# A change to a kernel

A Trainium2 kernel in raw Bass. Each change is traced through the code before it is run; then its result is given, and at the end why.

## The inputs

The reference program's inputs, by name, type and shape:

~~~text
x: float32 [8, 112, 256]
ctx_1024: float32 [8, 375, 256]
mask_1xSxS2_ik0: int32 [1, 112, 375]
mask_BxSxS2_ik1: int32 [8, 112, 375]
g_xattn: float32 [4]
g_ffn: float32 [4]
L0_xattn_qkv_w: float32 [768, 256]
L0_xattn_qkv_b: float32 [768]
L0_xattn_sa_out_w: float32 [256, 256]
L0_xattn_sa_out_b: float32 [256]
L0_xattn_in_proj_w: float32 [768, 256]
L0_xattn_in_proj_b: float32 [768]
L0_xattn_mha_out_w: float32 [256, 256]
L0_xattn_mha_out_b: float32 [256]
L0_xattn_lin1_w: float32 [1024, 256]
L0_xattn_lin1_b: float32 [1024]
L0_xattn_lin2_w: float32 [256, 1024]
L0_xattn_lin2_b: float32 [256]
L0_xattn_ln1_g: float32 [256]
L0_xattn_ln1_b: float32 [256]
L0_xattn_ln2_g: float32 [256]
L0_xattn_ln2_b: float32 [256]
L0_xattn_ln3_g: float32 [256]
L0_xattn_ln3_b: float32 [256]
L0_ffn_W_r: float32 [256, 256]
L0_ffn_W_k: float32 [256, 256]
L0_ffn_W_v: float32 [256, 256]
L0_ffn_mu_r: float32 [256]
L0_ffn_mu_k: float32 [256]
L1_xattn_Wq: float32 [256, 128]
L1_xattn_bq: float32 [128]
L1_xattn_Wk: float32 [256, 128]
L1_xattn_bk: float32 [128]
L1_xattn_Wv: float32 [256, 128]
L1_xattn_bv: float32 [128]
L1_xattn_Wo: float32 [128, 256]
L1_xattn_bo: float32 [256]
L1_ffn_gate_w: float32 [16, 256]
L1_ffn_Wg: float32 [16, 512, 256]
L1_ffn_Wu: float32 [16, 512, 256]
L1_ffn_Wd: float32 [16, 256, 512]
L1_ffn_Ws_g: float32 [512, 256]
L1_ffn_Ws_u: float32 [512, 256]
L1_ffn_Ws_d: float32 [256, 512]
L2_xattn_Wq: float32 [256, 256]
L2_xattn_bq: float32 [256]
L2_xattn_Wk: float32 [256, 256]
L2_xattn_bk: float32 [256]
L2_xattn_Wv: float32 [256, 256]
L2_xattn_bv: float32 [256]
L2_xattn_Wo: float32 [256, 256]
L2_xattn_bo: float32 [256]
L2_ffn_ln1_w: float32 [2, 256]
L2_ffn_ln1_b: float32 [2, 256]
L2_ffn_ln2_w: float32 [2, 256]
L2_ffn_ln2_b: float32 [2, 256]
L2_ffn_wq: float32 [2, 256, 256]
L2_ffn_wk: float32 [2, 256, 256]
L2_ffn_wv: float32 [2, 256, 256]
L2_ffn_wo: float32 [2, 256, 256]
L2_ffn_bq: float32 [2, 256]
L2_ffn_bk: float32 [2, 256]
L2_ffn_bv: float32 [2, 256]
L2_ffn_bo: float32 [2, 256]
L2_ffn_gate_w: float32 [2, 256, 8]
L2_ffn_gate_b: float32 [2, 8]
L2_ffn_e_w1: float32 [2, 8, 256, 1024]
L2_ffn_e_b1: float32 [2, 8, 1024]
L2_ffn_e_w2: float32 [2, 8, 1024, 256]
L2_ffn_e_b2: float32 [2, 8, 256]
L3_xattn_w_q: float32 [256, 1024]
L3_xattn_w_k: float32 [256, 1024]
L3_xattn_w_v: float32 [256, 1024]
L3_xattn_w_o: float32 [1024, 256]
L3_ffn_w_gate: float32 [1024, 256]
L3_ffn_w_up: float32 [1024, 256]
L3_ffn_w_down: float32 [256, 1024]
~~~

## The kernel

This version passes the check below. Parts that the changes do not touch are left out, as marked.

~~~python
from contextlib import ExitStack
import numpy as np
import concourse.bass as bass
from concourse import mybir
F32 = mybir.dt.float32
BF16 = mybir.dt.bfloat16
I32 = mybir.dt.int32
U32 = mybir.dt.uint32
ALU = mybir.AluOpType
ACT = mybir.ActivationFunctionType
AX_X = mybir.AxisListType.X
B, T, C = 8, 112, 256
S2 = 375
P = 128
KC = C // P
LANES = 4
ITERS = B // LANES
# ... lines 18 to 34 left out
ROUND = 1.5 * 2.0 ** 23
# ... lines 36 to 41 left out
class Signal:
    def __init__(self, sem, base, times, lanes):
        self.sem, self.base, self.times, self.lanes = sem, base, times, lanes
    def at(self, it, r=0, j=0):
        return self.sem, it * (self.times * self.lanes) + (self.base + r * self.lanes + j + 1)
ONCE = ("rinv_ready", "rinv_spread", "rinv_out", "rinv_T", "o_T", "probs_turned", "probs_T", "probs_rest_T",
        "probs_used")
def phase_signals(known, make, turns, one, lanes, times):
    signals = {}
    for name, n in times.items():
# ... lines 52 to 56 left out
        sem, base = known[name]
# ... lines 58 to 60 left out
class Attention:
    def __init__(self, tiles, heads, d, keys, key_tiles, wq, wk, wv, bq=None, bk=None, bv=None,
# ... lines 63 to 69 left out
        self.group = 2 if self.whole_pairs else 1
        self.steps = heads // self.group
        self.stay = 2 if self.paired and not self.whole_pairs else 1
        self.wq, self.wk, self.wv, self.bq, self.bk, self.bv = wq, wk, wv, bq, bk, bv
        self.mask, self.guard, self.scale = mask, guard, float(d) ** -0.5
# ... lines 75 to 77 left out
    def rows(self, s, j):
        n = self.strip_of(s, j)
        return slice(n * self.strip, (n + 1) * self.strip)
# ... lines 81 to 85 left out
def flamingo(nc, A, out):
    ctx = ExitStack()
    with ctx:
        def sb(name, shape, dt=F32):
            return ctx.enter_context(nc.sbuf_tensor(name, shape, dt))
# ... lines 91 to 93 left out
        def phase(turns, one=(), lanes=LANES, **times):
            return phase_signals(known, make, turns, one, lanes, times)
# ... lines 96 to 117 left out
        rowmin = sb("rowmin", [T, LANES, 4])
        rowsum = sb("rowsum", [T, LANES, 8])
        rinv = sb("rinv", [T, LANES, 8])
        parity = sb("head_parity", [P, 2])
        parity_q = sb("head_parity_scaled", [P, 2])
        parity_row = sb("column_parity", [P, 2, P])
        omu = sb("one_minus_mu", [P, 4])
        norm0 = sb("norm_columns_l0", [P, 4, KC])
        normf = sb("norm_columns_f", [P, 8, KC])
        one_col = sb("one_column", [P, 1])
        zero_col = sb("zero_column", [P, 1])
        iota8 = sb("expert_number", [T, E2])
        gate_b = sb("moe_gate_bias", [T, 2, E2])
        cw = sb("moe_weight", [T, B, TOP2])
        gsm = sb("gate_small", [T, 8, LANES, E2])
        gix = sb("gate_index", [T, LANES, E2], U32)
        ids = sb("seq_experts", [T, B, TOP2], I32)
        b1q = sb("moe_b1", [P, SEQ_SLOTS, FF // P])
        tok_slot = sb("token_slots", [T, PAIRS], U32)
        tok_ids = sb("chunk_experts", [1, MAX_TURNS * TOK_SLOTS + 1], I32)
# ... lines 138 to 143 stand in the diff
        region1 = sb("region1", [P, 8720])
        stream = sb("stream", [P, 8192])
        LB = 4864
        arena = sb("arena", [P, LANES * LB])
        at = {"n": 0}
        def cut(region, words, dt=F32):
            n = at["n"]
            at["n"] = n + words
            ap = region[:, n:n + words]
            return ap if dt == F32 else ap.bitcast(dt)
        def three(ap, k):
            return ap.rearrange("p (k n) -> p k n", k=k)
        w_sv, w_so = three(cut(region0, 512), 2), three(cut(region0, 512), 2)
        w_q0, w_k0, w_v0, w_o0 = (three(cut(region0, 512), 2) for _ in range(4))
        w_l1, w_l2 = three(cut(region0, 2048), 2), three(cut(region0, 2048), 8)
        w_r, w_k, w_v = (three(cut(region0, 512), 2) for _ in range(3))
        w_q1, w_k1, w_v1 = (three(cut(region0, 256), 2) for _ in range(3))
        w_o1 = three(cut(region0, 256), 1)
        assert at["n"] <= 9728
# ... lines 163 to 229 left out
        h_rows = [[w[0:T, :] for w in wide], [stream[0:T, n + j * FF:n + (j + 1) * FF] for j in range(LANES)]]
# ... lines 231 to 235 left out
        tinies = [tiny, three(arena[0:T, off["w"] + 1024:off["w"] + 1024 + 20 * LANES], 20)]
# ... lines 237 to 248 left out
        before = arena[0:T, LB + n:LB + n + T]
# ... lines 250 to 278 left out
        NORM_A, NORM_B, NORM_A2, NORM_B2 = range(4)
        def f_norms(l):
            return (0, 2, 4, 5) if l == 0 else (0, 1, 2, 3)
        def norm_counts(n, of_x=1):
            m = n - of_x
            return dict(stats_done=m, var_ready=m, veps_ready=2 * m, rstd_ready=2 * m, normed=n)
# ... lines 285 to 340 left out
        UNITS = 2 * LANES
        X_MAX_AT, X_ROUND_AT, H_MAX_AT = (0, 10), (4, 15), ((8, 9, 14, 19), (20, 21, 22, 23))
        p_l3f = phase(ITERS, one + ("tiny_done",), normed=1, rows_step=3, tiny_done=10, rounded=1,
                      quantized=2, turned=1, xq_ready=1, g_u_out=2, g_relu=2, g_sq=2, h_part=2,
                      q2_turned=1, q2T_ready=1, proj_out=1, x_added=1)
        (s_const, s_wl0, s_wl1, s_wl3, s_rows2, s_wf1, s_raw3, s_x, s_set, s_half,
# ... lines 347 to 370 left out
        def x_stats(v, u, group, ready=None):
            for j in range(LANES):
                if ready is not None:
                    wait_first(v, *ready(j))
                v.bn_stats(x_sums[:, j, :], x_at(group, j)).then_inc(s_xst, 1)
# ... lines 376 to 378 left out
            turn_of = bass.ds(group * LANES, LANES)
            wait_first(v, s_xvar, u * LANES + LANES)
            v.tensor_copy(x_mean[:, turn_of], x_mv[:, :, 0])
            v.tensor_scalar(x_veps[:, turn_of], x_mv[:, :, 1], EPS, None, ALU.add).then_inc(s_xveps, 1)
        def x_rstds(g, u, group):
            turn_of = bass.ds(group * LANES, LANES)
            wait_first(g, s_xveps, u + 1)
            g.tensor_tensor(x_rstd[:, turn_of], x_veps[:, turn_of], minus_half[0:T, :], ALU.pow).then_inc(s_xrstd, 1)
        def x_norm(v, k, p, it, dst):
            wait_first(v, s_xrstd, it + (use[k] + 1))
            for j in range(LANES):
                b = it * LANES + j
                v.tensor_scalar(dst(j), x_at(it, j), x_mean[:, bass.ds(b, 1)], x_rstd[:, bass.ds(b, 1)],
                                ALU.subtract, ALU.mult).then_inc(p["normed"].sem, 1)
        def x_stats_ahead(v, k, p, it):
            x_stats(v, it + (use[k] + 1), (ITERS - 1) - it, lambda j: p["x_added"].at(it - 1, 0, j))
        def norm_stats(v, p, it, r, src, ready=None):
# ... lines 396 to 403 left out
        def norm_rstd(g, p, it, r):
            for h in range(2):
                wait_first(g, *p["var_ready"].at(it, r, 2 * h + 1))
                of = slice(2 * h, 2 * h + 2)
                g.tensor_scalar(veps[:, of], mv[:, of, 1], EPS, None, ALU.add).then_inc(p["veps_ready"].sem, 1)
                g.wait_ge(*p["veps_ready"].at(it, 2 * r + h))
                g.tensor_tensor(rstd[:, of], veps[:, of], minus_half[0:T, of], ALU.pow).then_inc(p["rstd_ready"].sem, 1)
        def norm_apply(v, p, it, r, src, dst):
            for j in range(LANES):
                if j % 2 == 0:
                    v.wait_ge(*p["rstd_ready"].at(it, 2 * r + j // 2))
                v.tensor_scalar(dst(j), src(j), mv[:, j, 0:1], rstd[:, j:j + 1], ALU.subtract,
                                ALU.mult).then_inc(p["normed"].sem, 1)
# ... lines 417 to 419 left out
        def turn(pe, p, it, r, rn, src, idle=0, free=None):
            keep_busy(pe, bank_t[3], idle)
            for j in range(LANES):
                if free is not None:
                    pe.wait_ge(*free(j))
                pe.wait_ge(*p["normed"].at(it, rn, j))
                for c in range(KC):
                    last = pe.transpose(bank_t[j][:, c * T:(c + 1) * T], src[j][:, c * P:(c + 1) * P],
                                        ident[0:T, 0:T])
                last.then_inc(p["turned"].sem, 1)
# ... lines 430 to 433 left out
        def keep_turned_affine(act, p, it, r, g, b):
            for j in range(LANES):
                act.wait_ge(*p["turned"].at(it, r, j))
                for c in range(KC):
                    last = act.activation(xT[j][:, c, :], bank_t[j][:, c * T:(c + 1) * T], ACT.Identity,
                                          bias=b[:, c:c + 1], scale=g[:, c:c + 1])
# ... lines 440 to 442 left out
        def keep_second(act, p, it, g, b):
            for j in range(LANES):
                act.wait_ge(*p["turned"].at(it, 1, 3 if j == 2 else j))
                for c in range(KC):
                    last = act.activation(h2w[j][:, it, c * T:(c + 1) * T], turned_second(j, c), ACT.Identity,
                                          bias=b[:, c:c + 1], scale=g[:, c:c + 1])
# ... lines 449 to 458 left out
        def attend_tensor(pe, a, p, it, rx, keys_of, keys_ready, onto=None):
            def keys_queries(m, j):
                f = slice(m * P, (m + 1) * P)
# ... lines 462 to 471 left out
            def values_of(m, j):
                f = slice(m * P, (m + 1) * P)
# ... lines 474 to 476 left out
                for t in range(a.key_tiles):
                    ks = slice(t * a.key_w, (t + 1) * a.key_w)
# ... lines 479 to 481 left out
            def scores_of(r):
                m, s = r // a.steps, r % a.steps
                for j in range(LANES):
# ... lines 485 to 494 left out
                    pe.matmul(bank_s[j][0:T, 0:a.group * a.keys], lhs, rhs, start=True, stop=True)\
                        .then_inc(p["scores"].sem, 1)
            def turn_probs(r):
# ... lines 498 to 505 left out
                for j in range(LANES):
                    pe.wait_ge(*p["probs"].at(it, r, j))
                    for i in range(a.group * a.key_tiles):
# ... lines 509 to 512 left out
            def outputs_of(r):
# ... lines 514 to 520 left out
                n = a.group * a.key_tiles
                for first in range(0, LANES, a.strips):
                    for i in range(n):
                        for j in range(first, min(first + a.strips, LANES)):
# ... lines 525 to 583 left out
        def attend_vector(v, a, p, it, between=None):
            def keep_q(m, j):
                ps, b = bank_s[j][:, Q_AT:Q_AT + T], None if a.bq is None else col(a.bq, m)
                if a.whole_pairs:
                    v.wait_ge(*p["kq_out"].at(it, m, j))
                    for e in range(2):
                        v.tensor_scalar(split[j][:, e, :], bank_s[j][:, 0:T], col(a.bk, m), parity[:, e:e + 1],
                                        ALU.add, ALU.mult)
                else:
                    v.wait_ge(*p["k_ready"].at(it, m, j))
                if b is None:
                    last = v.tensor_scalar(qT[j][:, 0, :], ps, -a.scale, None, ALU.mult)
                elif a.paired and not a.whole_pairs:
                    for e in range(2):
                        last = v.tensor_scalar(split[j][:, e, :], ps, b, a.q_rows[:, e:e + 1], ALU.add, ALU.mult)
                else:
                    last = v.tensor_scalar(qT[j][:, 0, :], ps, b, -a.scale, ALU.add, ALU.mult)
                last.then_inc(p["q_ready"].sem, 1)
            def keep_v(m, j):
# ... lines 603 to 607 left out
                else:
                    bv = a.bv[0:a.key_w, m * P:(m + 1) * P].unsqueeze(1).broadcast_to([a.key_w, a.key_tiles, P])
                    last = v.tensor_tensor(vd, vs, bv, ALU.add)
                last.then_inc(p["v_ready"].sem, 1)
            def mask_and_min(r):
                if r >= 2:
                    wait_first(v, *p["probs_turned"].at(it, r - 2))
                for j in range(LANES):
                    wait_first(v, *p["scores"].at(it, r, j))
                    for i in range(a.group):
                        ks, n = slice(i * a.keys, (i + 1) * a.keys), r % 2 * 2 + i
                        last = nc.vector.tensor_tensor_reduce(
                            out=a.masked(r, j)[0:T, ks], in0=bank_s[j][0:T, ks], in1=a.mask(j), scale=1.0,
                            scalar=3.0e38, op0=ALU.add, op1=ALU.min, accum_out=rowmin[:, j, n:n + 1])
# ... lines 622 to 677 left out
        def attend_scalar(act, a, p, it):
            def keep_k(m, j):
# ... lines 680 to 684 left out
                else:
                    last = act.activation(kT[j][:, 0:a.keys], bank_s[j][:, 0:a.keys], ACT.Identity,
                                          bias=col(a.bk, m))
                last.then_inc(p["k_ready"].sem, 1)
            def exps(r, j):
                act.wait_ge(*p["rowmin_ready"].at(it, r, j))
                for i in range(a.group):
                    ks, h, n = slice(i * a.keys, (i + 1) * a.keys), a.head(r % a.steps, j, i), r % 2 * 2 + i
                    e = a.masked(r, j)[0:T, ks]
                    last = act.activation(e, e, ACT.Exp, bias=rowmin[:, j, n:n + 1], scale=-1.0,
# ... lines 695 to 732 left out
        def attend_gpsimd(g, a, p, it, between=None):
# ... lines 734 to 756 left out
        def project_out(pe, p, it, r, w, ready, onto=False, stop=True):
# ... lines 758 to 766 left out
        def add_gated(v, p, it, src, gate, ready):
            for j in range(LANES):
                v.wait_ge(*ready(j))
                v.scalar_tensor_tensor(x_at(it, j), src(j), gates[0:T, gate:gate + 1], x_at(it, j), ALU.mult,
                                       ALU.add).then_inc(p["x_added"].sem, 1)
# ... lines 772 to 806 left out
        end = {k: (v.sem, v.base + n) for k, (v, n) in {
            "l0x": (p_l0x["x_added"], B), "l0f": (p_l0f["x_added"], B), "l1x": (p_l1x["x_added"], B),
            "sh": (p_sh["added"], B), "l2x": (p_l2x["x_added"], B), "l3x": (p_l3x["x_added"], B),
            "l3f": (p_l3f["x_added"], B), "f0": (p_f[0]["acc_ready"], B), "f1": (p_f[1]["acc_ready"], B),
# ... lines 811 to 813 left out
        def _(sp):
# ... lines 815 to 933 left out
                    if n == 2:
                        sp.wait_ge(*p_f[1]["g_out"].at(ITERS - 1, 0, LANES - 1))
                    if n >= SEQ_SLOTS:
                        sp.wait_ge(*p_m[1]["e_out"].at(0, n - SEQ_SLOTS))
                    if 2 <= n < SEQ_SLOTS:
                        sp.wait_ge(s_qw[n - 1], 48)
                    seq_expert(it, r)
            for j in range(LANES):
                context("l3", 0, j, p_m[1]["gu_out"].at(0, 2 * (SEQ_ITEMS + TOP2 * (j + 1)) - 1))
            for j in range(LANES):
                context("l3", 1, j, p_l3x["v_out"].at(0, a3.tiles - 1, j))
            for it in range(ITERS):
                for j in range(LANES):
                    sp.wait_ge(*p_l3f["x_added"].at(it, 0, j))
                    b = it * LANES + j
                    load(out[b], X[:, b, :], s_out)
            sp.wait_ge(s_out, 16 * B)
        @block.gpsimd
        def _(g):
# ... lines 953 to 959 stand in the diff
                        x_rstds(g, it + (use[name] + 1), (ITERS - 1) - it)
                    for r in range(before):
                        norm_rstd(g, p, it, r)
                    if a is not None:
                        attend_gpsimd(g, a, p, it)
                    for r in range(before, before + after):
                        norm_rstd(g, p, it, r)
            x_rstds(g, use["l0x"], 0)
            for it in range(ITERS):
                p = p_l0x
                x_rstds(g, it + (use["l0x"] + 1), (ITERS - 1) - it)
                norm_rstd(g, p, it, 0)
                g.wait_ge(s_const, 16 * 5)
                for n, name in enumerate(("ln3_g", "ln3_b")):
                    g.tensor_scalar(made[:, n, :], row(name), gates[0:T, 0:1], None, ALU.mult)                        .then_inc(p["rows_made"].sem, 1)
                g.tensor_tensor(made[:, 2, :], row("ln2_b"), row("lin2_b"), ALU.add).then_inc(p["rows_made"].sem, 1)
                g.wait_ge(*p["rows_made"].at(it, 2))
                for j in range(LANES):
                    g.tensor_tensor(x_at(it, j), x_at(it, j), made[:, 1, :], ALU.add).then_inc(p["x_shifted"].sem, 1)
                attend_gpsimd(g, a0, p, it)
                norm_rstd(g, p, it, 1)
                for j in range(LANES):
                    g.wait_ge(*p["normed"].at(it, 2, j))
                    g.tensor_tensor(xa[j], xn[j], row("ln2_g"), ALU.mult).then_inc(p["residual"].sem, 1)
                for j in range(LANES):
                    g.wait_ge(*p["residual"].at(it, 0, j))
                    g.tensor_tensor(xa[j], xa[j], made[:, 2, :], ALU.add).then_inc(p["residual"].sem, 1)
                norm_rstd(g, p, it, 2)
            chain(p_l0f, 0, name="l0f")
            chain(p_l1x, 0, a1, name="l1x")
            x_rstds(g, use["rt"] + 1, 1)
# ... lines 991 to 997 stand in the diff
                g.wait_ge(s_half, n + 1)
                g.tensor_tensor(b, a, x_mv[:, :, 1], ALU.mult).then_inc(s_half, 1)
                g.wait_ge(s_half, n + 2)
                g.tensor_scalar(a, b, EPS, None, ALU.add).then_inc(s_half, 1)
                g.wait_ge(s_half, n + 3)
                g.tensor_tensor(b, a, minus_half[0:T, :], ALU.pow).then_inc(s_half, 1)
                g.wait_ge(s_half, n + 4)
                g.tensor_tensor(tiny[:, 16 + group, :], b, x_rstd[:, of], ALU.mult).then_inc(s_half, 1)
            p = p_l2x
            x_rstds(g, use["l2x"] + 1, 1)
            attend_gpsimd(g, a2, p, 0)
            x_rstds(g, use["l2x"] + 2, 0)
            rstds_twice(0)
            attend_gpsimd(g, a2, p, 1)
            x_rstds(g, use["f0"] + 1, 1)
            rstds_twice(1)
            p = p_f[0]
            for it in range(ITERS):
                attend_gpsimd(g, af[0], p, it)
# ... lines 1017 to 1019 left out
            g.wait_ge(*p["normed"].at(0, f_norms(0)[NORM_B2], LANES - 1))
# ... lines 1021 to 1058 left out
            norm_rstd(g, p, 0, NORM_A)
# ... lines 1060 to 1065 left out
            for i in range(3):
                g.tensor_scalar(raw3[i], raw3[i], wabs[:, 2, i:i + 1], ROUND, ALU.mult, ALU.add).then_inc(s_tern, 1)
            for i in range(3):
                g.wait_ge(s_tern, i + 1)
                g.tensor_scalar(raw3[i], raw3[i], -ROUND, 1.0, ALU.add, ALU.min).then_inc(s_tern, 1)
# ... lines 1071 to 1079 left out
        def _(act):
# ... lines 1081 to 1090 left out
            for it in range(ITERS):
# ... lines 1092 to 1097 left out
                for j in range(LANES):
                    act.wait_ge(*p["hid"].at(it, 0, j))
                    for m in range(0, 4):
                        last = act.activation(OT[j][:, m, :], bank_s[j][:, m * T:(m + 1) * T], ACT.Relu,
                                              bias=col("lin1_b", m))
                    last.then_inc(p["hid_a"].sem, 1)
            for it in range(ITERS):
                p = p_l0f
                for h in range(2):
                    act.wait_ge(*p["turned"].at(it, 0, 2 * h + 1))
                    for i in range(4):
                        last = act.activation(pair_of(h, off["e"] + i * T + 1, T - 1),
                                              psum[:, 4 + 2 * h:6 + 2 * h, i % 2 * T:i % 2 * T + T - 1], ACT.Identity,
                                              scale=omu[:, i:i + 1])
# ... lines 1112 to 1122 left out
            for it in range(ITERS):
# ... lines 1124 to 1129 left out
                for j in range(LANES):
                    act.wait_ge(*p["lmax"].at(it, 0, j))
                    act.activation(score[:, it * LANES + j, :], bank_s[j][0:T, 0:E1], ACT.Exp,
                                   bias=rsc[:, 0, j:j + 1], accum_out=rsc[:, 1, j:j + 1]).then_inc(p["lexp"].sem, 1)
# ... lines 1134 to 1175 left out
            def seq_gelu(n):
                if n >= 2:
                    act.wait_ge(*p_m[1]["e_out"].at(0, n - 2))
                for m in range(8):
                    if m % 4 == 0:
                        act.wait_ge(*p_m[1]["gu_out"].at(0, 2 * n + m // 4))
                    last = act.activation(seq_hid(n % 2)[:, m * T:(m + 1) * T],
                                          bank[n % 2 * 2 + m // 4][:, m % 4 * T:(m % 4 + 1) * T],
                                          ACT.Gelu, bias=b1q[:, n % SEQ_SLOTS, m:m + 1])
                    if m % 4 == 3:
                        last.then_inc(p_m[1]["e_gelu"].sem, 1)
            for l in range(2):
                p = p_f[l]
                first2 = f_norms(l)[NORM_A2]
                for it in range(ITERS):
# ... lines 1191 to 1198 left out
                    for j in range(LANES):
                        wait_first(act, *p["normed"].at(0, first2 + it, j))
# ... lines 1201 to 1217 left out
                with act.Fori(0, turns) as it:
                    for r in range(TOK_SLOTS):
                        if r >= 2:
                            act.wait_ge(*p_m[0]["tok_y_out"].at(it, r - 2))
                        for m in range(8):
                            if m % 4 == 0:
                                act.wait_ge(*p_m[0]["tok_h_out"].at(it, 2 * r + m // 4))
                            last = act.activation(tok_hid[r % 2][:, m * P:(m + 1) * P],
                                                  bank[r % 2 * 2 + m // 4][:, m % 4 * P:(m % 4 + 1) * P],
                                                  ACT.Gelu, bias=b1q[:, r, m:m + 1])
                            if m % 4 == 3:
                                last.then_inc(p_m[0]["tok_gelu"].sem, 1)
            for it in range(ITERS):
                keep_turned(act, p_l3x, it, 0)
                attend_scalar(act, a3, p_l3x, it)
            p = p_l3f
            def relu_of(u):
                act.wait_ge(*p["g_u_out"].at(0, 0, u))
                act.activation(ga[u % 4], gate_bank[u % 3][0:T, :], ACT.Relu).then_inc(p["g_relu"].sem, 1)
# ... lines 1237 to 1242 stand in the diff
                    square_of(u - 1)
# ... lines 1244 to 1250 stand in the diff
            pe.wait_ge(s_set, 2)
            for e in range(2):
                last = pe.matmul(bank[0][:, e * P:(e + 1) * P], parity[:, e:e + 1].broadcast_to([P, P]), ident[:, :],
                                 start=True, stop=True)
            last.then_inc(s_wsum, 1)
            pe.wait_ge(s_wl0, 16 * 3)
            for m in range(KC):
                for c in range(KC):
                    last = pe.transpose(bank[1][:, (m * KC + c) * P:(m * KC + c + 1) * P], w_sv[:, c, m * P:(m + 1) * P],
                                        ident[:, :])
            last.then_inc(s_fold, 1)
            pe.wait_ge(s_folded, 2)
            for c in range(KC):
                for m in range(KC):
                    pe.matmul(bank[2][:, c * C:(c + 1) * C], sv_T[:, m * KC + c, :], w_so[:, m, :], start=(m == 0),
                              stop=False)
                last = pe.matmul(bank[2][:, c * C + c * P:c * C + (c + 1) * P], ident[:, :], ident[:, :], start=False,
                                 stop=True)
            last.then_inc(s_fold, 1)
# ... lines 1270 to 1281 left out
            pe.wait_ge(s_half, 3)
            turn_rows_of(bank[1], (ROWS.index("ln1_g"), ROWS.index("ln1_b"), ROWS.index("ln2_g"), ROWS.index("ln2_b")))
            for it in range(ITERS):
                p = p_l0x
                turn(pe, p, it, 0, 0, xn, 8)
# ... lines 1287 to 1295 left out
                turn(pe, p, it, 1, 1, xn, 14)
# ... lines 1297 to 1301 left out
                turn(pe, p, it, 2, 2, xn, 14)
# ... lines 1303 to 1311 left out
            for it in range(ITERS):
                p = p_l0f
                turn(pe, p, it, 0, 0, xn, 8)
# ... lines 1315 to 1325 left out
            for it in range(ITERS):
                p = p_l1x
                turn(pe, p, it, 0, 0, xn, 8)
# ... lines 1329 to 1333 left out
            for it in range(ITERS):
                for j in range(LANES):
                    pe.wait_ge(*p["normed"].at(it, 0, j))
# ... lines 1337 to 1412 left out
            for it in range(ITERS):
                p = p_l2x
                turn(pe, p, it, 0, 0, xn, 5)
# ... lines 1416 to 1454 left out
                pe.wait_ge(*p["e_gelu"].at(0, 2 * n + 1))
                matmuls(pe, bank[4 + n % 2][0:T, 0:C],
                        [(seq_hid(n % 2)[:, m * T:(m + 1) * T], w2[:, m, :]) for m in range(8)])\
                    .then_inc(p["e_out"].sem, 1)
            def turn_second(it):
                p = p_f[1]
                keep_busy(pe, bank_t[3], 14)
                for j in range(LANES):
                    pe.wait_ge(*p["normed"].at(0, NORM_A2 + it, j))
                    for c in range(KC):
                        last = pe.matmul(bank[7][:, j * KC + c:j * KC + c + 1], xn[j][:, c * P:(c + 1) * P],
                                         tiny[:, 14, 0:1], start=True, stop=True)
                last.then_inc(p["hmean_sum"].sem, 1)
                for j in range(LANES):
                    for c in range(KC):
                        last = pe.transpose(turned_second(j, c), xn[j][:, c * P:(c + 1) * P], ident[0:T, 0:T])
                    last.then_inc(p["turned"].sem, 1)
            for l in range(2):
                p, first, at_norm = p_f[l], (xn, y), f_norms(l)
# ... lines 1474 to 1480 stand in the diff
                                  lambda j: add_on(pe, j, row2(l, "bo"), more=accs[j][:, it, :]))
                    project_out(pe, p, it, 0, w_f[l][3], lambda j: p["o_T"].at(it, af[l].tiles - 1), onto=True)
                    if l == 1:
                        turn_second(it)
                        pe.wait_ge(*p["hmean_ready"].at(it))
                        for j in range(LANES):
                            last = matmuls(pe, bank[7][0:T, 256 + j * E2:256 + (j + 1) * E2],
                                           [(hmean[:, 1, j, c:c + 1].broadcast_to([P, T]), w_f[1][4][:, c, :])
                                            for c in range(KC)])
                        last.then_inc(p["g_out"].sem, LANES)
                        continue
                    turn(pe, p, it, 1, (at_norm[NORM_A2 + it]) - it * p["normed"].times, [h[:, it, :] for h in hrow], 14)
                    for j in range(LANES):
                        pe.wait_ge(*p["xT_ready"].at(it, 1, j))
                        matmuls(pe, bank_t[j][0:T, 2 * T:2 * T + E2],
                                [(xT[j][:, c, :], w_f[l][4][:, c, :]) for c in range(KC)]).then_inc(p["g_out"].sem, 1)
                pe.wait_ge(*p["acc_kept"].at(1, 0, LANES - 1))
                if l == 1:
                    items = ITERS * SEQ_ITEMS
# ... lines 1500 to 1570 left out
                pe.wait_ge(s_half, 3)
# ... lines 1572 to 1574 left out
            def turn_quantized(it):
                p = p_l3f
# ... lines 1577 to 1585 left out
            for it in range(ITERS):
                p = p_l3x
                turn(pe, p, it, 0, 0, xn if it else [a[:, 0, :] for a in accs], 12 if it else 0,
# ... lines 1589 to 1593 left out
            p = p_l3f
            def gate_up_of(u):
                it, j, h = u // UNITS, u % UNITS // 2, u % 2
# ... lines 1597 to 1623 left out
            for u in range(UNITS):
# ... lines 1625 to 1628 left out
            for u in range(UNITS, UNITS + 3):
                gate_up_of(u)
            turn_hidden(0, 0)
            gate_up_of(UNITS + 3)
            gate_up_of(UNITS + 4)
            down_of(0, 0)
            turn_hidden(0, 1)
            gate_up_of(UNITS + 5)
            gate_up_of(UNITS + 6)
            down_of(0, 1)
            turn_hidden(0, 2)
            gate_up_of(UNITS + 7)
# ... lines 1641 to 1643 left out
            pe.wait_ge(*p["h_part"].at(0, 0, UNITS + 5))
# ... lines 1645 to 1651 left out
        def _(v):
# ... lines 1653 to 1655 left out
            v.tensor_scalar(omu[:, :], col("mu_r", 0, 4), -1.0, 1.0, ALU.mult, ALU.add).then_inc(s_set, 1)
            v.tensor_reduce(parity[:, :], col("head_rows", 0, 8).rearrange("p (n k) -> p k n", k=2), AX_X, ALU.add)\
                .then_inc(s_set, 1)
            v.wait_ge(s_half, 3)
            v.wait_ge(s_set, 2)
            v.tensor_scalar(parity_q[:, :], parity[:, :], -a2.scale, None, ALU.mult).then_inc(s_set, 1)
# ... lines 1662 to 1665 left out
            for it in range(ITERS):
# ... lines 1667 to 1674 left out
                for j in range(LANES):
                    v.wait_ge(*p["hid"].at(it, 0, j))
                    for m in range(4, 8):
                        last = v.tensor_scalar(OT[j][:, m, :], bank_t[j][:, (m - 4) * T:(m - 3) * T],
                                               col("lin1_b", m), 0.0, ALU.add, ALU.max)
                    last.then_inc(p["hid_b"].sem, 1)
                def sums_of(h):
                    for j in range(2 * h, 2 * h + 2):
                        v.wait_ge(*p["proj_out"].at(it, 2, j))
                        v.wait_ge(*p["residual"].at(it, 1, j))
                        v.tensor_tensor(y[j], bank_s[j][0:T, 0:C], xa[j], ALU.add).then_inc(p["summed"].sem, 1)
# ... lines 1686 to 1690 left out
                def scaled_of(h):
                    for j in range(2 * h, 2 * h + 2):
                        v.wait_ge(*p["var_ready"].at(it, 2, j))
                        v.scalar_tensor_tensor(y[j], y[j], mv[:, j, 0:1], made[:, 0, :], ALU.subtract,
                                               ALU.mult).then_inc(p["normed"].sem, 1)
                def added_of(h):
                    v.wait_ge(*p["rstd_ready"].at(it, 4 + h))
                    for j in range(2 * h, 2 * h + 2):
                        v.wait_ge(*p["normed"].at(it, 3, j))
                        v.wait_ge(*p["x_shifted"].at(it, 0, j))
                        v.scalar_tensor_tensor(x_at(it, j), y[j], rstd[:, j:j + 1], x_at(it, j), ALU.mult,
                                               ALU.add).then_inc(p["x_added"].sem, 1)
# ... lines 1703 to 1712 left out
            for it in range(ITERS):
# ... lines 1714 to 1716 left out
                for h in range(2):
                    v.wait_ge(*p["mixed_prev"].at(it, h))
                    for i in range(4):
                        last = v.scalar_tensor_tensor(
                            pair_of(h, (off["q"] if i < 2 else off["p"]) + i % 2 * T, T),
                            psum[:, 4 + 2 * h:6 + 2 * h, i % 2 * T:(i % 2 + 1) * T], col("mu_r", i),
                            pair_of(h, off["e"] + i * T, T), ALU.mult, ALU.add)
# ... lines 1724 to 1787 left out
            for i in range(B // 2):
# ... lines 1789 to 1791 left out
                for s in range(2):
                    b = 2 * i + s
                    v.wait_ge(*p_sh["e_out"].at(i, 0, s))
                    v.scalar_tensor_tensor(X[:, b, :], bank[3 * s + 2][0:T, 0:C], gates[0:T, 5:6], X[:, b, :],
                                           ALU.mult, ALU.add).then_inc(p_sh["added"].sem, 1)
# ... lines 1797 to 1810 left out
            def gates_first(p, l, it):
                if l == 1:
                    v.wait_ge(*p["g_out"].at(it, 0, LANES - 1))
                    v.tensor_tensor(gsm[:, 0, :, :], three(bank[7][0:T, 256:256 + LANES * E2], LANES),
                                    gate_b[:, 1, :].unsqueeze(1).broadcast_to([T, LANES, E2]), ALU.add)\
                        .then_inc(p["g_val"].sem, LANES)
                for j in range(LANES if l == 0 else 0):
                    v.wait_ge(*p["g_out"].at(it, 0, j))
                    v.tensor_tensor(gsm[:, 0, j, :], bank_t[j][0:T, 2 * T:2 * T + E2], gate_b[:, l, :], ALU.add)\
# ... lines 1820 to 1833 left out
            def gates_second(p, l, it):
                of = slice(it * LANES, (it + 1) * LANES)
                v.wait_ge(*p["g_topf"].at(it))
                for k in range(TOP2):
                    chosen_k = picks_of[:, of, k, :] if l == 0 else gsm[:, 2 + k, :, :]
# ... lines 1839 to 1845 left out
                v.tensor_scalar(tiny[:, 2, :], tiny[:, 1, :], 1.0, None, ALU.add).then_inc(p["g_step"].sem, 1)
# ... lines 1847 to 1852 left out
                for k in range(TOP2):
                    chosen_k = picks_of[:, of, k, :] if l == 0 else gsm[:, 2 + k, :, :]
# ... lines 1855 to 1858 left out
                v.tensor_tensor(gsm[:, 4 + 2 * it, :, :], gsm[:, 2, :, :], gsm[:, 3, :, :], ALU.add)\
                    .then_inc(p["g_cw"].sem, 1)
                v.tensor_copy(cw[:, of, :], tiny[:, 3:3 + TOP2, :].rearrange("t k j -> t j k"))\
                    .then_inc(p["cw_spread"].sem, LANES)
            def add_tokens(it, j):
                v.wait_ge(s_yg[j], TOP2 * (it + 1) * 16)
                for k in range(TOP2):
                    if k:
                        v.wait_ge(s_tokadd, it * SEQ_ITEMS + TOP2 * j + 1)
                    v.scalar_tensor_tensor(accs[j][:, it, :], tok_got[:, it, j, k, :], cw[:, it * LANES + j, k:k + 1],
                                           accs[j][:, it, :], ALU.mult, ALU.add).then_inc(s_tokadd, 1)
            def acc(it):
                return lambda j: accs[j][:, it, :]
            def norm_of_tokens(p, it, add=False):
                for h in range(2):
                    for j in range(2 * h, 2 * h + 2):
                        if add:
                            add_tokens(it, j)
                        v.wait_ge(s_tokadd, it * SEQ_ITEMS + TOP2 * (j + 1))
                        v.bn_stats(stats[:, j, :], accs[j][:, it, :]).then_inc(p["stats_done"].sem, 1)
                    for j in range(2 * h, 2 * h + 2):
# ... lines 1880 to 1886 stand in the diff
                                    ALU.mult).then_inc(p["normed"].sem, 1)
            def norm_once(p, it, lanes_of):
                for j in lanes_of:
                    b = it * LANES + j
                    v.tensor_scalar(accs[j][:, it, :], X[:, b, :], x_mean[:, b:b + 1], x_rstd[:, b:b + 1], ALU.subtract,
                                    ALU.mult).then_inc(p["normed"].sem, 1)
            def summed_out(j):
                return bank_s[j][0:T, 0:C]
            def second_norm(p, l, it, dst):
                n = it if l == 0 else NORM_A2 + it
                norm_stats(v, p, 0, n, summed_out, lambda j: p["proj_out"].at(it, 0, j))
                norm_apply(v, p, 0, n, summed_out, dst)
                if l == 1:
                    v.wait_ge(*p["hmean_sum"].at(it))
                    for c in range(KC):
                        last = v.tensor_scalar(hmean[:, 1, :, c], three(bank[7][:, 0:LANES * KC], LANES)[:, :, c],
                                               normf[:, 6, c:c + 1],
                                               normf[:, 7, c:c + 1], ALU.mult, ALU.add)
                    last.then_inc(p["hmean_ready"].sem, 1)
                gates_first(p, l, it)
            def add_pair(n):
# ... lines 1908 to 1913 left out
                v.scalar_tensor_tensor(dst, bank[4 + n % 2][0:T, 0:C], cw[:, it * LANES + j, k:k + 1], dst,
                                       ALU.mult, ALU.add).then_inc(p_m[1]["added"].sem, 1)
            def add_l2_ffn(it):
                for j in range(LANES):
                    b = it * LANES + j
                    v.wait_ge(*p_m[1]["added"].at(0, TOP2 * b + 1))
                    v.scalar_tensor_tensor(X[:, b, :], accs[j][:, it, :], gates[0:T, 6:7], X[:, b, :], ALU.mult,
                                           ALU.add).then_inc(s_gadd, 1)
            v.wait_ge(*end["l2x"])
            for l in range(2):
                p = p_f[l]
                v.wait_ge(s_rows2, 16 if l == 0 else 32)
                lanes_of = range(LANES)
                if l == 0:
                    norm_twice(p, 0, xn, lanes_of)
                    norm_once(p, 0, lanes_of)
# ... lines 1930 to 1932 left out
                else:
# ... lines 1934 to 1937 left out
                    norm_apply(v, p, 0, NORM_A, acc(0), lambda j: xn[j])
# ... lines 1939 to 1961 left out
                v.tensor_reduce(used, fill, AX_X, ALU.add).then_inc(s_route, 1)
# ... lines 1963 to 1971 left out
                v.tensor_reduce(idf[:, 0:n], held[:, 0:n, :], AX_X, ALU.add)
                v.tensor_reduce(idf[:, n:n + 1], held[:, n, 0:MAX_TURNS], AX_X, ALU.add).then_inc(s_tid, 1)
                v.wait_ge(s_route, 6)
                v.tensor_reduce(placef, place, AX_X, ALU.add).then_inc(s_route, 1)
# ... lines 1976 to 1981 left out
                with v.Fori(0, turns) as it:
                    p = p_m[0]
                    def keep_rows(r):
# ... lines 1985 to 1987 left out
                        for c in range(KC):
                            last = v.tensor_scalar(tok_xT[r % 2][:, c, :], bank[6 + r % 2][:, c * P:(c + 1) * P],
                                                   normf[:, 2, c:c + 1], normf[:, 3, c:c + 1], ALU.mult, ALU.add)
# ... lines 1991 to 2001 left out
                for i in range(3):
                    v.tensor_reduce(wabs[:, 0, i:i + 1], raw3[i], AX_X, ALU.add, apply_absolute_value=True)\
# ... lines 2004 to 2014 left out
            def normalize_x(it):
                x_norm(v, "l3f", p_l3f, it, lambda j: x_rows[it][j])
            def largest_x(it):
                for j in range(LANES):
                    v.wait_ge(*p_l3f["normed"].at(it, 0, j))
                    v.tensor_reduce(tinies[it][:, 0, j:j + 1], x_rows[it][j], AX_X, ALU.max, apply_absolute_value=True)\
                        .then_inc(p_l3f["rows_step"].sem, 1)
            def scale_x(it):
                t, done, first = tinies[it], p_l3f["tiny_done"], 5 * it
                v.wait_ge(*p_l3f["rows_step"].at(0, 0, X_MAX_AT[it] + LANES - 1))
                v.tensor_scalar(t[:, 1, :], t[:, 0, :], EPS, None, ALU.max).then_inc(done.sem, 1)
                v.wait_ge(*done.at(0, first))
                v.reciprocal(t[:, 2, :], t[:, 1, :]).then_inc(done.sem, 1)
                v.tensor_tensor(t[:, 6, :], t[:, 1, :], t[:, 1, :], ALU.mult).then_inc(done.sem, 1)
                v.wait_ge(*done.at(0, first + 1))
                v.tensor_scalar(t[:, 3, :], t[:, 2, :], 127.0, None, ALU.mult).then_inc(done.sem, 1)
                v.wait_ge(*done.at(0, first + 2))
                v.scalar_tensor_tensor(t[:, 7, :], t[:, 6, :], cube_scale[0:T, 1:2], t[:, 1, :], ALU.mult, ALU.mult)\
                    .then_inc(done.sem, 1)
            def round_x(it):
                v.wait_ge(*p_l3f["tiny_done"].at(0, 5 * it + 3))
                for j in range(LANES):
                    v.tensor_scalar(x_steps[it][j], x_rows[it][j], tinies[it][:, 3, j:j + 1], ROUND, ALU.mult, ALU.add)\
                        .then_inc(p_l3f["rows_step"].sem, 1)
            def quantize_x(it):
                for j in range(LANES):
                    v.wait_ge(*p_l3f["rows_step"].at(0, 0, X_ROUND_AT[it] + j))
                    if it:
                        v.wait_ge(*p_l3f["turned"].at(0, 0, j))
                    v.tensor_scalar(qx[j], x_steps[it][j], ROUND, 127.0, ALU.subtract, ALU.min)\
                        .then_inc(p_l3f["quantized"].sem, 1)
            def keep_quantized(it):
                for j in range(LANES):
                    v.wait_ge(*p_l3f["turned"].at(it, 0, LANES - 1))
                    v.tensor_scalar(xqT[j], three(turn_bank[:, j * 2 * T:(j + 1) * 2 * T], 2), -128.0, None, ALU.max)\
                        .then_inc(p_l3f["xq_ready"].sem, 1)
            def multiply(u):
                it, j, h = u // UNITS, u % UNITS // 2, u % 2
                v.wait_ge(*p_l3f["g_sq"].at(0, 0, u))
                v.tensor_tensor(h_rows[it][j][:, h * 512:(h + 1) * 512], ga[u % 4], up_bank[u % 3][0:T, :], ALU.mult)\
                    .then_inc(p_l3f["h_part"].sem, 1)
            def largest_hidden(it, j):
                v.wait_ge(*p_l3f["h_part"].at(0, 0, it * UNITS + 2 * j + 1))
                v.tensor_reduce(tinies[it][:, 8, j:j + 1], h_rows[it][j], AX_X, ALU.max, apply_absolute_value=True)\
                    .then_inc(p_l3f["rows_step"].sem, 1)
            def scale_hidden(it):
                t, done, first = tinies[it], p_l3f["tiny_done"], 10 + 5 * it
                v.wait_ge(*done.at(0, 5 * it + 4))
                v.wait_ge(*p_l3f["rows_step"].at(0, 0, H_MAX_AT[it][LANES - 1]))
                v.tensor_tensor(t[:, 9, :], t[:, 8, :], t[:, 7, :], ALU.mult).then_inc(done.sem, 1)
                v.wait_ge(*done.at(0, first))
                v.tensor_scalar(t[:, 10, :], t[:, 9, :], EPS, None, ALU.max).then_inc(done.sem, 1)
                v.wait_ge(*done.at(0, first + 1))
                v.reciprocal(t[:, 11, :], t[:, 10, :]).then_inc(done.sem, 1)
                v.tensor_scalar(t[:, 13, :], t[:, 10, :], 1.0 / 127.0, ffn_out_scale[0:T, 0:1], ALU.mult, ALU.mult)\
                    .then_inc(done.sem, 1)
# ... lines 2071 to 2081 stand in the diff
                    v.wait_ge(*p_l3f["q2_turned"].at(0, 0, j))
                v.tensor_scalar(hq[j], h_rows[it][j], ROUND, 127.0, ALU.subtract, ALU.min)\
                    .then_inc(p_l3f["quantized"].sem, 1)
            def keep_hidden(it, j):
                v.wait_ge(*p_l3f["q2_turned"].at(it, 0, j))
                if it:
                    v.wait_ge(*p_l3f["proj_out"].at(0, 0, j))
                v.tensor_scalar(hqT[j], three(turn_bank[:, 0:8 * T], 8), -128.0, None, ALU.max)\
                    .then_inc(p_l3f["q2T_ready"].sem, 1)
            def add_ffn(it, j):
                v.wait_ge(*p_l3f["proj_out"].at(it, 0, j))
                v.scalar_tensor_tensor(x_at(it, j), down_bank[0:T, 0:C], tinies[it][:, 13, j:j + 1], x_at(it, j), ALU.mult,
                                       ALU.add).then_inc(p_l3f["x_added"].sem, 1)
            v.wait_ge(s_gadd, B)
            for it in range(ITERS):
                p = p_l3x
                if it:
                    x_norm(v, "l3x", p, it, lambda j: xn[j])
                x_stats_ahead(v, "l3x", p, it)
                if it:
# ... lines 2102 to 2106 left out
                add_gated(v, p, it, lambda j: bank_s[j][0:T, 0:C], 3, lambda j: p["proj_out"].at(it, 0, j))
            p = p_l3f
            x_stats(v, use["l3f"] + 1, 1, lambda j: p_l3x["x_added"].at(ITERS - 1, 0, j))
            lanes_of = range(LANES)
            def hidden_pair(it, j):
                multiply(it * UNITS + 2 * j)
                multiply(it * UNITS + 2 * j + 1)
            hidden_pair(0, 0)
            largest_hidden(0, 0)
            hidden_pair(0, 1)
            normalize_x(1)
            largest_hidden(0, 1)
            hidden_pair(0, 2)
            largest_x(1)
            largest_hidden(0, 2)
            scale_x(1)
            hidden_pair(0, 3)
            round_x(1)
            largest_hidden(0, 3)
            quantize_x(1)
# ... lines 2127 to 2134 stand in the diff
            largest_hidden(1, 0)
            hidden_pair(1, 1)
            keep_hidden(0, 1)
            largest_hidden(1, 1)
            add_ffn(0, 0)
            hidden_pair(1, 2)
            keep_hidden(0, 2)
            largest_hidden(1, 2)
            add_ffn(0, 1)
            hidden_pair(1, 3)
            keep_hidden(0, 3)
# ... lines 2146 to 2157 stand in the diff
                    add_ffn(1, j - 1)
            add_ffn(1, LANES - 1)
def _lay_out(i):
    f = lambda n: np.asarray(i[n])
    tr = lambda a: np.ascontiguousarray(np.swapaxes(a, -1, -2))
    columns = lambda v: v.reshape(-1, P).T
    a = {"x": f("x"), "ctxT": np.ascontiguousarray(f("ctx_1024").transpose(2, 0, 1)),
         "mask1": f("mask_1xSxS2_ik0"), "mask2": f("mask_BxSxS2_ik1")}
    a["identity"] = np.eye(P, dtype=np.float32)
    a["iota"] = np.arange(P, dtype=np.float32).reshape(P, 1)
    a["iota8"] = np.arange(E2, dtype=np.float32)
    n = np.arange(T)
    a["before"] = (n[:, None] < n[None, :]).astype(np.float32)
    a["steps"] = np.concatenate([np.arange(MAX_TURNS * TOK_SLOTS), np.arange(MAX_TURNS) * TOK_SLOTS])\
        .astype(np.float32)[None]
    group, expert, e8 = np.arange(P) // E2, np.arange(P) % E2, np.arange(E2)
    same = expert[:, None] == expert[None, :]
    a["groups_before"] = (same & (group[:, None] < group[None, :])).astype(np.float32)
    a["of_expert"] = (expert[:, None] == e8[None, :]).astype(np.float32)
    a["chunks_before"] = np.float32(P) * (e8[:, None] < expert[None, :])
# ... lines 2178 to 2237 left out
~~~

## The check

Each version is built for the chip and then run in the instruction-level simulator with its race detector on. The run must end, and the outputs must be finite and agree with the reference within bounds. A version can fail by a data race, a semaphore race, a deadlock, NaN or inf, wrong values, a read of memory that it has not written, or a refusal by the build. The simulator fills memory that was never written with NaN and refuses most reads of bytes that still belong to an earlier tile.

## Change 1, to the kernel above

~~~diff
--- before.py
+++ after.py
@@ -138,6 +138,7 @@
         hmean = sb("h_mean", [P, 2, LANES, KC])
         tiny = sb("tiny", [T, 20, LANES])
         wabs = sb("weight_abs", [P, 3, 3])
+        round_col = sb("round_column", [P, 1])
         ffn_out_scale = sb("ffn_out_scale", [P, 1])
         cube_scale = sb("cube_scale", [P, 2])
         region0 = sb("region0", [P, 9728])
@@ -953,7 +954,8 @@
             g.memset(minus_half[:, :], -0.5).then_inc(s_half, 1)
             g.memset(one_col[:, :], 1.0).then_inc(s_half, 1)
             g.memset(zero_col[:, :], 0.0).then_inc(s_half, 1)
-            g.wait_ge(s_half, 3)
+            g.memset(round_col[:, :], ROUND).then_inc(s_half, 1)
+            g.wait_ge(s_half, 4)
             def chain(p, before, a=None, after=0, name=None):
                 for it in range(ITERS):
                     if name is not None:
@@ -991,7 +993,7 @@
             x_rstds(g, use["l2x"], 0)
             g.wait_ge(s_set, 4)
             def rstds_twice(group):
-                of, n = slice(group * LANES, (group + 1) * LANES), 3 + 5 * group
+                of, n = slice(group * LANES, (group + 1) * LANES), 4 + 5 * group
                 a, b = tiny[:, 15, :], tiny[:, 18, :]
                 g.wait_ge(s_xrstd, use["f0"] + group + 1)
                 g.tensor_tensor(a, x_rstd[:, of], x_rstd[:, of], ALU.mult).then_inc(s_half, 1)
@@ -1237,6 +1239,11 @@
             def square_of(u):
                 act.wait_ge(*p["g_relu"].at(0, 0, u))
                 act.activation(ga[u % 4], ga[u % 4], ACT.Square).then_inc(p["g_sq"].sem, 1)
+            def round_rows(it, j):
+                if j % 2 == 0:
+                    act.wait_ge(*p["tiny_done"].at(0, 10 + 5 * it + 4))
+                act.activation(h_rows[it][j], h_rows[it][j], ACT.Identity, bias=round_col[0:T, :],
+                               scale=tinies[it][:, 12, j:j + 1]).then_inc(p["rounded"].sem, 1)
             relu_of(0)
             for u in range(1, 2 * UNITS):
                 if u == UNITS:
@@ -1244,7 +1251,12 @@
                 relu_of(u)
                 if u != UNITS:
                     square_of(u - 1)
+                if u in (UNITS + 1, UNITS + 2):
+                    round_rows(0, 2 * (u - UNITS) - 2)
+                    round_rows(0, 2 * (u - UNITS) - 1)
             square_of(2 * UNITS - 1)
+            for j in range(LANES):
+                round_rows(1, j)
         @block.tensor
         def _(pe):
             pe.wait_ge(s_x, 16 * 4)
@@ -1474,7 +1486,7 @@
                 if l == 1:
                     pe.wait_ge(s_wf1, 80)
                 for it in range(ITERS):
-                    turn(pe, p, it, 0, (at_norm[NORM_A + it]) - it * p["normed"].times, first[it], 0 if it else 30,
+                    turn(pe, p, it, 0, (at_norm[NORM_A + it]) - it * p["normed"].times, first[it], 0 if it else ([8, 45][l]),
                          (lambda j: p["xT_ready"].at(0, 1, 3 if j == 2 else j) if l == 1 and j < 3
                           else p["g_val"].at(0, 0, j)) if it else None)
                     attend_tensor(pe, af[l], p, it, 0, lambda j: xT[j], None,
@@ -1880,7 +1892,7 @@
                         v.wait_ge(*p["stats_done"].at(0, it, j))
                         v.bn_aggr(mv[:, j, :], stats[:, j, :]).then_inc(p["var_ready"].sem, 1)
             def norm_twice(p, it, dst, lanes_of):
-                v.wait_ge(s_half, 3 + 5 * (it + 1))
+                v.wait_ge(s_half, 4 + 5 * (it + 1))
                 for j in lanes_of:
                     b = it * LANES + j
                     v.tensor_scalar(dst[j], X[:, b, :], x_mean[:, b:b + 1], tiny[:, 16 + it, j:j + 1], ALU.subtract,
@@ -2071,11 +2083,6 @@
                 v.wait_ge(*done.at(0, first + 2))
                 v.scalar_tensor_tensor(t[:, 12, :], t[:, 11, :], 127.0, t[:, 7, :], ALU.mult, ALU.mult)\
                     .then_inc(done.sem, 1)
-            def round_hidden(it, j):
-                if j == 0:
-                    v.wait_ge(*p_l3f["tiny_done"].at(0, 10 + 5 * it + 4))
-                v.tensor_scalar(h_rows[it][j], h_rows[it][j], tinies[it][:, 12, j:j + 1], ROUND, ALU.mult, ALU.add)\
-                    .then_inc(p_l3f["rounded"].sem, 1)
             def quantize_hidden(it, j):
                 v.wait_ge(*p_l3f["rounded"].at(0, it, j))
                 if it:
@@ -2127,8 +2134,6 @@
             scale_hidden(0)
             keep_quantized(1)
             for j in lanes_of:
-                round_hidden(0, j)
-            for j in lanes_of:
                 quantize_hidden(0, j)
             hidden_pair(1, 0)
             keep_hidden(0, 0)
@@ -2146,12 +2151,9 @@
             largest_hidden(1, 3)
             add_ffn(0, 2)
             scale_hidden(1)
-            round_hidden(1, 0)
             add_ffn(0, 3)
-            for j in range(1, LANES):
-                round_hidden(1, j)
-                quantize_hidden(1, j - 1)
-            quantize_hidden(1, LANES - 1)
+            for j in lanes_of:
+                quantize_hidden(1, j)
             for j in lanes_of:
                 keep_hidden(1, j)
                 if j:
~~~

### Trace

1. The hunks, in the diff's order.
 - (a) New SBUF tensor `round_col` [P, 1] fp32.
 - (b) GpSimd gets a fourth startup memset on `s_half`, and its own wait goes from 3 to 4.
 - (c) `rstds_twice` base `n` goes from 3 + 5·group to 4 + 5·group.
 - (d) ScalarE gets `round_rows(it, j)`: it waits on `tiny_done`, rewrites `h_rows[it][j]` and increments `rounded`.
 - (e) The calls come at u = UNITS+1 and UNITS+2 for it 0, and after the last square for it 1.
 - (f) The PE `idle` count of `turn` at it 0 goes from 30 to 8 (l=0) or 45 (l=1); it touches `bank_t[3]`.
 - (g) The `norm_twice` wait goes from 3 to 4 + 5·(it+1).
 - (h) Vector's `round_hidden` is removed.
 - (i) Its calls are removed in both tails, and the `quantize_hidden(1, j)` calls form one loop.

2. Space and operands. The new tensor is 4 bytes per partition before any padding. The full total cannot be formed from the printed allocations, and the growth is tiny. The activation takes an fp32 SBUF row in and out, bias `round_col[0:T, :]` of [112, 1] and scale `tinies[it][:, 12, j:j + 1]` of [112, 1]. The Trainium skill's ScalarE page gives scale and bias as immediates or per-partition pointers, so the form is legal. The engine touches no PSUM in it.

3. `s_half` counts. The memsets bring it to 4. Group 0 has n = 4: the five ops bring it to 5, 6, 7, 8, 9, and the inner waits are n+1..n+4 = 5..8. Group 1 has n = 9: increments 10..14, waits 10..13. `norm_twice` waits 9 for it 0 and 14 for it 1, which are the last increments of the two groups. These agree.

4. Do the waits left at 3 (`pe.wait_ge(s_half, 3)`, `v.wait_ge(s_half, 3)`) now admit a different increment? The new memset is placed after `minus_half`, `one_col` and `zero_col`, so the third increment is still `zero_col`'s. All four come from one queue, and the Trainium skill's PSUM page calls the GpSimd queue strict FIFO. Its GPSIMD page warns that cores run ahead individually, but an instruction's completion needs all eight cores, and each core takes its shares in order. The fourth memset therefore cannot complete before the third. Value 3 still means the three old columns are written. None of the printed waits at 3 guards `round_col`.

5. Who orders `round_col` before ScalarE's first read? ScalarE does not wait on `s_half` in the printed new code. The chain is: GpSimd's memset is covered by `g.wait_ge(s_half, 4)` before group 0's increments. Vector's `norm_twice(p, 0, xn, lanes_of)` waits `s_half` 9. Vector much later increments `tiny_done`, and ScalarE waits for that. The chain closes the read.

6. `tiny_done` index. The signal has one lane. `scale_x` gives five increments per it (t1, t2, t6, t3, t7), ten in all. `scale_hidden` gives five (t9, t10, t11, t13, t12). `at(0, 10 + 5 * it + 4)` is base + 15 for it 0 and base + 20 for it 1. Program order on Vector is `scale_x(1)`, then `scale_hidden(0)`, then `scale_hidden(1)`, so 15 is t12 of group 0 and 20 is t12 of group 1. The wait at j = 0 and j = 2 covers j = 1 and j = 3 on the same queue.

7. Accesses to `h_rows[0][j]`. `multiply` writes both halves on Vector, and `largest_hidden(0, j)` reads them. `scale_hidden(0)` waits `rows_step` index 14, which is lane 3's maximum, after lanes 0..2 in the same queue. Only then can t12 appear, so ScalarE's in-place write follows all earlier accesses. Afterwards `quantize_hidden` waits `rounded.at(0, it, j)`. `rounded=1` over two iterations is eight increments: ScalarE gives (0,0),(0,1) at u=9, (0,2),(0,3) at u=10, then (1,0)..(1,3), matching base+1..base+8.

8. Could another buffer sharing those bytes now be hit, since rounding can overlap `keep_quantized(1)`? That op writes `xqT` while `h_rows[0]` holds live products, and the old order also wrote `xqT` before those products were rounded and used. The row stays live from `multiply` to `quantize_hidden`, and the rewrite is in place. No byte outside the live interval is touched.

9. Deadlock, first half. ScalarE at u=8 does square 7 and relu 8. At u=9 it does relu 9, square 8, rounds 0 and 1. At u=10 it does relu 10, square 9, rounds 2 and 3. Vector does `scale_hidden(0)`, `keep_quantized(1)`, `quantize_hidden(0, 0..3)`, then multiply 8 and 9. So Vector's quantizes now need relu 10, hence `g_u_out` 10. PE issues gate-ups 8, 9 and 10 before `turn_hidden(0, 0)`. Does gate-up 10 need multiply 8? Its banks are index 10 % 3 = 1, last used by u=7, and `ga[2]` was last read by multiply 6. Multiplies 6 and 7 are `hidden_pair(0, 3)`, before `scale_hidden(0)`. The body of `gate_up_of` is left out; the ring indices need nothing later. No cycle is shown.

10. After that, multiply 8 and 9 find squares 8 and 9 already issued. Relu 11 needs gate-up 11, which stands behind `turn_hidden(0, 0)`; that needs `quantize_hidden(0, 0)`, which is met. Gate-up 11 reuses bank 2, freed by multiply 8. Square 10 follows relu 11, and multiply 10 comes later, in `hidden_pair(1, 1)`. A middle trip closes.

11. Deadlock, second half. Square 15 feeds multiply 15 in `hidden_pair(1, 3)`, then the maximum, then `scale_hidden(1)`, then `rounded` 5..8 from ScalarE. `add_ffn(0, 2)` and `add_ffn(0, 3)` depend on group 0's down projection, not on group 1's rounding. `quantize_hidden(1, 0)` stood after `add_ffn(0, 3)` before as well. PE's printed wait `h_part` UNITS+5 is met by `hidden_pair(1, 2)`.

12. What did the removed Vector wait on `tiny_done` also guard? `add_ffn` reads `tinies[it][:, 13, ...]`, which Vector wrote itself. The Trainium skill's VectorE page warns that the DRAIN after each op does not make a same-engine read after write safe. Vector now waits `rounded`, incremented by ScalarE after its wait at 15 or 20, which counts t13 and t12. `add_ffn(0, 0)` follows `quantize_hidden(0, ...)`, and `add_ffn(1, ...)` follows `quantize_hidden(1, ...)`. The guard survives transitively.

13. Values. Old: h·s rounded, then + ROUND rounded. New: fma(h, s, ROUND), one rounding. ROUND = 1.5·2^23 forces an integer either way, differing only very near ties. Identity through a linear segment adds no meaningful error, and `quantize_hidden` still subtracts ROUND and caps at 127. The Trainium skill says Identity has a 1 ULP budget; a one-step slip would be one quantization step in 127, rare.

14. The idle counts. `keep_busy(pe, bank_t[3], idle)` already ran with 30 at the same place for both l. Counts 8 and 45 repeat the same access with the same ordering. Its body is left out, and nothing printed indexes by the count.

15. Forecast. No fault was found. Unseen `s_half` waits at higher values and the body of `gate_up_of` remain the residual risks. The riskiest new access is ScalarE's in-place write of `h_rows[0][j]`, closed by `act.wait_ge(*p["tiny_done"].at(0, 10 + 5 * it + 4))` and by Vector's `rounded` wait. The version is expected to pass.

Verdict before the run: it passes the check (chance of passing: 90 in 100).

### Result

The version passed the check. It also gave the right result on a Trainium2 chip.

## Why change 1 passed

A near version failed with a data race:

~~~text
RaceCondition: Single-core race (core 0)
READ(tiny) without proper synchronization with prior op WRITE(tiny) which is Pool instruction #115, but this READ is only synchronized with Pool instructions through #114.
Prior Instruction I-1133 :  PL TensorTensor wait:S[x_rstd_ready]>=11 out=[dt.float32@tiny_set+60:[[80, 112], [1, 4]]] in=[dt.float32@x_rstd_set:[[8, 112], [1, 4]], dt.float32@x_rstd_set:[[8, 112], [1, 4]]] op=AluOpType.mult  update:S[constants_set]++1
[cut]
~~~

From that version to this one:

~~~diff
--- before.py
+++ after.py
@@ -994,5 +994,5 @@
             g.wait_ge(s_set, 4)
             def rstds_twice(group):
-                of, n = slice(group * LANES, (group + 1) * LANES), 3 + 5 * group
+                of, n = slice(group * LANES, (group + 1) * LANES), 4 + 5 * group
                 a, b = tiny[:, 15, :], tiny[:, 18, :]
                 g.wait_ge(s_xrstd, use["f0"] + group + 1)
@@ -1893,5 +1893,5 @@
                         v.bn_aggr(mv[:, j, :], stats[:, j, :]).then_inc(p["var_ready"].sem, 1)
             def norm_twice(p, it, dst, lanes_of):
-                v.wait_ge(s_half, 3 + 5 * (it + 1))
+                v.wait_ge(s_half, 4 + 5 * (it + 1))
                 for j in lanes_of:
                     b = it * LANES + j
~~~

The easiest break was the shared count on `s_half`. The fourth memset moves every later value on that semaphore up by one, so each wait behind it must move too. `n = 4 + 5 * group` does that: group 0 takes the count from 4 to 9 with inner waits 5 to 8, and group 1 from 9 to 14 with waits 10 to 13. `v.wait_ge(s_half, 4 + 5 * (it + 1))` then asks for 9 and 14, the last increments.

The near version kept 3 in both places. I-1133 is the first product of group 0: it writes `tiny` at +60, row 15, which is `a`. The reader is not named; likely it is the next multiply, whose wait `n + 1` was 4, already met by the memsets. That is the reported read synchronized only through #114. `norm_twice` waiting for 13 for it 1 could also have passed before the fifth operation of group 1 wrote row 17; no run shows that race. Before the change, three memsets made base 3 exact.

The rule, from the code and the message, is that a wait meant to cover a producer must ask for a count which includes it. What the near version does on a chip was not run.

The moved rounding holds through `tiny_done` at 15 and 20 before ScalarE reads row 12, and through `rounded` before Vector quantizes.

The trace in hindsight. The forecast was right. Step 3 decided it: its recount of 5 to 8, 9, 10 to 13 and 14 is what the near version gets wrong.

Step 7 is false in "`rows_step` index 14, which is lane 3's maximum". `H_MAX_AT[0][LANES - 1]` is 19; 14 is lane 2's. The ordering it argues still holds, since 19 is the last maximum of group 0.

Steps 9 and 10 rested partly on the left-out body of `gate_up_of`, and step 14 on that of `keep_busy`. The pass settles step 15's doubts, unseen `s_half` waits and `gate_up_of`, in the simulator; the chip run gave the right result too. It also bounds step 13's rounding difference for the tested inputs.

To carry over. When an increment is inserted ahead of others on a counting semaphore, recount every later wait on it, on the same engine and on others, and check that each asks for a count that includes its producer and that is reached.
